# A change to a kernel

A Trainium2 kernel in raw Bass. Each change is traced through the code before it is run; then its result is given, and at the end why.

## The inputs

From the reference program:

~~~python
kernel_name = 'mk_gnn_resnorm_d1_gnn_r8_62d724'
~~~

The reference program's inputs, by name, type and shape:

~~~text
x: float32 [8192, 256]
src: int32 [131072]
dst: int32 [131072]
edge_attr_64: float32 [131072, 64]
L0_gnn_w_e: float32 [64, 256]
L0_gnn_b_e: float32 [256]
L0_gnn_w1: float32 [256, 256]
L0_gnn_b1: float32 [256]
L0_gnn_w2: float32 [256, 256]
L0_gnn_b2: float32 [256]
L0_gnn_bn1_g: float32 [256]
L0_gnn_bn1_b: float32 [256]
L0_gnn_in_w: float32 [768, 256]
L0_gnn_in_b: float32 [768]
L0_gnn_out_w: float32 [256, 256]
L0_gnn_out_b: float32 [256]
L0_gnn_bn2_g: float32 [256]
L0_gnn_bn2_b: float32 [256]
L0_gnn_m_w1: float32 [256, 512]
L0_gnn_m_b1: float32 [512]
L0_gnn_m_w2: float32 [512, 256]
L0_gnn_m_b2: float32 [256]
L0_gnn_bn3_g: float32 [256]
L0_gnn_bn3_b: float32 [256]
~~~

## The kernel

This version passes the check below. Parts that the changes do not touch are left out, as marked.

~~~python
from contextlib import ExitStack
import concourse.bass as bass
from concourse import mybir
fp32 = mybir.dt.float32
f32r = mybir.dt.float32r
i32 = mybir.dt.int32
ALU = mybir.AluOpType
ACT = mybir.ActivationFunctionType
AX = mybir.AxisListType
N, C, E, ED = 8192, 256, 131072, 64
H, NPG = 4, 32
DH = C // H
CC = C // 128
P = 128
TG = 8
GE = TG * P
NG = E // GE
PG = TG // 2
NP = NG * PG
IT = 32
GI = NG // IT
TI = GI * PG // 2
ND = NP // 2
NB = N // IT
NX = 8
NM = 6
NEA = 3
AHEAD = 3
XB = 8
XB_ROWS = N // XB // P
XB_PAIR = 2 * XB * PG + 16
SLACK = 2
BN_SCALE = 1.0 / (1.0 + 1e-5) ** 0.5
LN_EPS = 1e-5
PER = N // NG
V_INB, V_B1, V_B2, V_G1, V_A1, V_OB, V_G2, V_A2, V_MB1, V_MB2, V_G3, V_A3 = (
    0, 6, 8, 10, 12, 14, 16, 18, 20, 24, 26, 28)
NV = 30
NODE_TURNS = 13
LAST_START = ND + 5
NODE_START = [TI * (j + 2) for j in range(IT - 1)] + [LAST_START]
TURNS = LAST_START + NODE_TURNS
def nodes_in(turn):
    return [(j, turn - at) for j, at in enumerate(NODE_START) if 0 <= turn - at < NODE_TURNS]
def heads_in(turn):
    return [(i, turn - TI * i) for i in range(IT) if 0 <= turn - TI * i < 2 * TI]
class Kept:
    pass
def gnn_layer(nc, t, out):
    k = Kept()
    k.t, k.out = t, out
    k.sum_dram = nc.dram_tensor("sum_dram", (N, C), fp32, kind="Internal").ap()
    k.oT_dram = nc.dram_tensor("oT_dram", (IT, P, CC, NB), fp32, kind="Internal").ap()
    k.xb_dram = nc.dram_tensor("xb_dram", (N, C), fp32, kind="Internal").ap()
    with ExitStack() as ctx:
        def sb(name, shape, dt=fp32):
            return ctx.enter_context(nc.sbuf_tensor(name, shape, dt))
        k.bank = [ctx.enter_context(nc.psum_tensor(f"bank{n}", [P, 512], fp32)) for n in range(6)]
        k.EA, k.G = k.bank[0:3], k.bank[3:5]
        k.both = ctx.enter_context(nc.psum_tensor("both", [P, 1024], fp32))
        k.X = [k.both[:, 0:512], k.bank[5], k.both[:, 512:1024]]
        k.aggT = sb("aggT", [P, CC, N])
        k.ident, k.iota = sb("ident", [P, P]), sb("iota", [P, P])
        k.even, k.eps = sb("even", [P, 1]), sb("eps", [P, 1])
        k.vecT = sb("vecT", [P, NV])
# ... lines 66 to 73 left out
        k.be_rows = sb("be_rows", [P, C])
        k.xrow = sb("xrow", [P, 2, XB_ROWS, C])
# ... lines 76 to 78 left out
        k.xg = sb("xg", [P, NX, 2 * C])
        k.ea = sb("ea", [P, NEA, 4 * P])
        k.mh, k.ml = sb("mh", [P, NM, 2 * C], f32r), sb("ml", [P, NM, 2 * C], f32r)
        k.onehot = sb("onehot", [P, 2, TG, P], f32r)
        k.agg = sb("agg", [P, C])
# ... lines 84 to 101 left out
def program(nc, k):
    t, EA, G, X = k.t, k.EA, k.G, k.X
    aggT, ident, vecT, s12 = k.aggT, k.ident, k.vecT, k.s12
    xg, ea, mh, ml, onehot = k.xg, k.ea, k.mh, k.ml, k.onehot
    with ExitStack() as ctx:
        def sem(name):
            return ctx.enter_context(nc.semaphore(name))
# ... lines 109 to 114 left out
        s_xrow = [sem(f"s_x_part_{n}") for n in range(2)]
        s_xadd, s_xbst = sem("s_be_added"), [sem(f"s_xb_stored_{n}") for n in range(2)]
# ... lines 117 to 121 left out
        s_ea = [sem(f"s_edge_attr_{n}") for n in range(NEA)]
        s_xg = [sem(f"s_gathered_{n}") for n in range(NX)]
        s_seedv = sem("s_x_b_e_seeded")
        s_seed, s_prod, s_mh, s_ml = (sem(n) for n in ("s_x_seeded", "s_ea_product", "s_msg_high",
                                                       "s_msg_low"))
        s_seg, s_agg, s_aggT, s_added = (sem(n) for n in (
            "s_pair_summed", "s_agg_copied", "s_agg_transposed", "s_agg_added"))
        s_pre = [sem(f"s_agg_preloaded_{n}") for n in range(2)]
        s_xT = [sem(f"s_xT_loaded_{n}") for n in range(3)]
        s_qc, s_v, s_vc = sem("s_q_k_copied"), sem("s_v"), sem("s_v_copied")
        s_sc, s_dif, s_exp, s_prob, s_soft = (sem(n) for n in (
# ... lines 133 to 139 left out
        s_r, s_st, s_mv, s_log, s_root, s_rs, s_y = (sem(n) for n in (
            "s_row", "s_stats", "s_variance", "s_log_variance", "s_root", "s_rstd_chain", "s_y"))
# ... lines 142 to 148 left out
        def _(sp):
            def load_ea(n):
                if n >= NEA:
                    sp.wait_ge(s_prod, 2 * (n - NEA) + 2)
                sp.dma_start(ea[:, n % NEA, :], t["ea"][n, :, :]).then_inc(s_ea[n % NEA], 16)
            def load_xT(i):
                if i >= 3:
                    sp.wait_ge(s_o, i - 2)
                    sp.wait_ge(s_v, i - 2)
                sp.dma_start(k.xT[:, i % 3, :, :], t["xT"][i, :, :, :]).then_inc(s_xT[i % 3], 16)
            def preload(i):
                if i >= 2:
                    sp.wait_ge(s_pre[i % 2], 16 * (i // 2))
                sp.dma_start(aggT[:, :, i * NB:(i + 1) * NB],
                             t["xT"][i, :, :, :]).then_inc(s_pre[i % 2], 16)
            sp.dma_start(k.srcs[:, 0:8 * TG], t["srcs"][:, 0:8 * TG]).then_inc(s_src, 16)
            sp.dma_start(k.dst_g[:, :], t["dst_g"]).then_inc(s_dstg, 16)
            load_ea(0)
            sp.dma_start(k.dst_p[:, :, :], t["dst_p"]).then_inc(s_dstp, 16)
            sp.dma_start(k.srcs[:, 8 * TG:], t["srcs"][:, 8 * TG:]).then_inc(s_src2, 16)
            load_ea(1)
            load_xT(0)
# ... lines 171 to 174 left out
            def load_part(m):
                if m >= 2:
                    sp.wait_ge(s_xbst[m % 2], 16 * (m // 2))
                sp.dma_start(k.xrow[:, m % 2, :, :], x_parts[m, :, :, :]).then_inc(s_xrow[m % 2], 16)
            for m in range(2):
                load_part(m)
            for turn in range(TURNS):
                i, p = turn // TI, turn % TI
                if turn % 2 == 1 and turn // 2 + 2 < NG:
                    load_ea(turn // 2 + 2)
                m = turn // 4
                if turn % 4 == 3 and m < XB:
                    sp.wait_ge(s_xadd, 2 * m + 2)
                    sp.dma_start(xb_parts[m, :, :, :], k.xrow[:, m % 2, :, :]
                                 ).then_inc(s_xbst[m % 2], 16)
                if turn % 4 == 1 and 2 <= m + 1 < XB:
                    load_part(m + 1)
                if p == 3 and i + AHEAD < IT:
                    preload(i + AHEAD)
                if p == 5 and i + 1 < IT:
                    load_xT(i + 1)
                for h, step in heads_in(turn):
# ... lines 197 to 200 left out
                for j, step in nodes_in(turn):
                    if step == 4:
                        if j == 0:
                            sp.wait_ge(s_scaled, 1)
                        if j >= 2:
                            sp.wait_ge(s_r, j - 1)
                        sp.dma_start(k.xn[:, j % 2, :, :], x_blocks[j, :, :, :]
                                     ).then_inc(s_xn[j % 2], 16)
# ... lines 209 to 212 left out
            def stored():
                for n in range(2):
                    sp.wait_ge(s_out[n], 16 * (IT // 2))
                    sp.wait_ge(s_ost[n], 16 * (IT // 2))
# ... lines 217 to 222 left out
        def _(pool):
# ... lines 224 to 232 left out
            for q in range(NP):
# ... lines 234 to 237 left out
                if q == XB_PAIR:
                    for n in range(2):
                        pool.wait_ge(s_xbst[n], 16 * (XB // 2))
                if NX <= q < XB_PAIR + NX:
                    pool.wait_ge(s_seedv, q - NX + 1)
                if q >= XB_PAIR + NX:
                    pool.wait_ge(s_seed, q - NX + 1 - XB_PAIR)
                for n in range(2):
                    at = 2 * q + n
                    pool.indirect_dma_start(
                        xg[:, q % NX, n * C:(n + 1) * C], None,
                        t["x"] if q < XB_PAIR else k.xb_dram[:, :],
                        bass.IndirectOffsetOnAxis(k.srcs[:, at:at + 1], 0)
                    ).then_inc(s_xg[q % NX], 16)
            with pool.If(pool.value_load(k.bad_i[0:1, 0:1], min_val=0, max_val=1) > 0):
                pool.wait_ge(s_go, 1)
                general_pool(nc, k, g, pool)
        @block.scalar
        def _(act):
            nc.scalar.preload_act_table_set("natural_log_exp_and_others")
            act.dma_start(k.be_rows[:, :], t["be_rows"]).then_inc(s_ber, 16)
            act.dma_start(k.we[:, :], t["we"]).then_inc(s_we, 16)
            act.dma_start(vecT[:, :], t["vec"]).then_inc(s_vec, 16)
# ... lines 261 to 266 left out
            act.dma_start(k.m2[:, :, :], t["m2"]).then_inc(s_m2, 16)
            def seed(q):
                act.wait_ge(s_xg[q % NX], 32 * (q // NX + 1))
                act.wait_ge(s_ml, q - 2)
                nc.scalar.copy(EA[q % 3][:, :], xg[:, q % NX, :]).then_inc(s_seed, 1)
            def high(q):
                act.wait_ge(s_prod, q // 2 + 1)
                nc.scalar.activation(mh[:, q % NM, :], EA[q % 3][:, :], ACT.Relu
                                     ).then_inc(s_mh, 1)
            def copy_agg(n):
                act.wait_ge(s_seg, 4 * n + 4)
                nc.scalar.copy(k.agg[:, :], G[n % 2][:, 0:C]).then_inc(s_agg, 1)
            def biased(to, of, bias, func):
                for c in range(CC):
                    ins = nc.scalar.activation(to[:, c, :], of[:, c * NB:(c + 1) * NB], func,
                                               bias=bias[:, c:c + 1])
                return ins
            def attention(i, step):
                if step == 0:
                    act.wait_ge(s_xT[i % 3], 16 * (i // 3 + 1))
                if step == 4:
                    if i == 0:
                        act.wait_ge(s_vec, 16)
                    biased(k.kT, X[0], vecT[:, V_INB + 2:V_INB + 4], ACT.Identity)
                    biased(k.qT, X[2], vecT[:, V_INB:V_INB + 2], ACT.Identity).then_inc(s_qc, 1)
                if step == 6:
                    act.wait_ge(s_dif, i + 1)
                    nc.scalar.activation(k.ex[:, :, :], k.dif[:, :, :], ACT.Exp,
                                         scale=DH ** -0.5).then_inc(s_exp, 1)
                if step == 9:
                    if i == IT - 1:
                        act.wait_ge(s_v, i + 1)
                    nc.scalar.copy(k.vn[:, :, :].rearrange("p b c -> p (b c)"), X[0][:, :]
                                   ).then_inc(s_vc, 1)
                if step == 11:
                    if i == IT - 1:
                        act.wait_ge(s_av, i + 1)
                    if i >= 2:
                        act.wait_ge(s_ost[i % 2], 16 * (i // 2))
                    nc.scalar.copy(k.oT[:, i % 2, :, :].rearrange("p c n -> p (c n)"), X[1][:, :]
                                   ).then_inc(s_oc, 1)
            def node(j, step):
                A, B, L, M, D = (X[1], X[1], X[1], X[2], X[2]) if j < IT - 1 else (
                    EA[0], EA[1], EA[2], EA[0], EA[1])
                if step == 1:
                    if j >= IT - 2:
                        act.wait_ge(s_p1, j + 1)
                    biased(k.h1, A, vecT[:, V_B1:V_B1 + 2], ACT.Relu).then_inc(s_h1, 1)
                if step == 5:
                    act.wait_ge(s_o, j + 1)
# ... lines 317 to 324 left out
                if step in (7, 8):
                    half = step - 7
                    if j >= IT - 3:
                        act.wait_ge(s_p3, 2 * j + half + 1)
                    biased(k.h2[:, 2 * half:2 * half + 2, :], (L, M)[half],
                           k.mb1[:, 2 * half:2 * half + 2], ACT.Relu).then_inc(s_h2, 1)
                if step == 11:
                    act.wait_ge(s_mv, j + 1)
# ... lines 333 to 338 left out
                                         ).then_inc(s_root, 1)
            for turn in range(TURNS):
                a, b = 2 * turn, 2 * turn + 1
                if XB_PAIR <= a + 2 < NP:
                    seed(a + 2)
                if a < NP:
                    high(a)
                if b < NP:
                    high(b)
                if XB_PAIR <= b + 2 < NP:
                    seed(b + 2)
                if turn % 2 == 1 and 3 <= turn <= 2 * NG + 1:
                    copy_agg(turn // 2 - 1)
                n = turn // 2 + 1
                if turn % 2 == 0 and 2 <= n < NG:
                    act.wait_ge(s_ea[n % NEA], 16 * (n // NEA + 1))
                for i, step in heads_in(turn):
                    attention(i, step)
# ... lines 357 to 362 left out
        def _(dve):
            made = [0]
            def step_of(ins):
                ins.then_inc(s_own, 1)
                made[0] += 1
            def settle():
                dve.wait_ge(s_own, made[0])
            def seed(q):
                dve.wait_ge(s_xg[q % NX], 32 * (q // NX + 1))
                if q < 3:
                    dve.wait_ge(s_set, 1)
                else:
                    dve.wait_ge(s_ml, q - 2)
                nc.vector.tensor_tensor(
                    EA[q % 3][:, :].rearrange("p (t c) -> p t c", c=C),
                    k.be_rows[:, :].unsqueeze(1).to_broadcast([P, 2, C]),
                    xg[:, q % NX, :].rearrange("p (t c) -> p t c", c=C), ALU.add
                ).then_inc(s_seedv, 1)
            lo, hi, base, bad, span, off = (k.lohi[:, n:n + 1] for n in range(6))
            dve.wait_ge(s_ident, 4)
            for n in range(2):
                ins = nc.vector.tensor_copy(G[n][:, 2 * P:3 * P], k.iota[:, :])
            step_of(ins)
            nc.vector.memset(k.eps[:, :], LN_EPS)
            step_of(nc.vector.memset(k.probT[:, :, :], 0.0))
            dve.wait_ge(s_ber, 16)
            for n in range(2):
                ins = nc.vector.tensor_copy(G[n][:, 3 * P:4 * P], k.be_rows[:, n * P:(n + 1) * P])
            step_of(ins)
            seed(0)
            seed(1)
            dve.wait_ge(s_dstg, 16)
            nc.vector.tensor_reduce(hi, k.dst_g[:, :], AX.X, ALU.max)
# ... lines 396 to 420 left out
            def weights(turn):
                if turn == 1:
                    dve.wait_ge(s_gam, 16)
                    dve.wait_ge(s_ow, 16)
                    dve.wait_ge(s_w2, 16)
                    dve.wait_ge(s_m2, 16)
                    for n, (w, blocks) in enumerate(((k.w2, CC), (k.owT, CC), (k.m2, 4))):
                        ins = nc.vector.scalar_tensor_tensor(
                            w[:, :, :], w[:, :, :], BN_SCALE,
                            k.gammas[:, n:n + 1, :].to_broadcast([P, blocks, C]),
                            ALU.mult, ALU.mult)
                    ins.then_inc(s_scaled, 1)
                    dve.wait_ge(s_vec, 16)
                    for n, v in enumerate((V_G1, V_G2, V_G3)):
                        ins = nc.vector.tensor_scalar(s12[:, 2 * n:2 * n + 2], vecT[:, v:v + 2],
                                                      BN_SCALE, None, ALU.mult)
                    step_of(ins)
                if turn == 2:
                    settle()
                    nc.vector.tensor_tensor(s12[:, 6:8], s12[:, 0:2], s12[:, 2:4], ALU.add)
                    nc.vector.tensor_tensor(k.c0[:, :], s12[:, 0:2], vecT[:, V_B2:V_B2 + 2],
                                            ALU.mult)
                    nc.vector.tensor_tensor(k.fold[:, :], s12[:, 2:4], vecT[:, V_OB:V_OB + 2],
                                            ALU.mult)
                    step_of(nc.vector.tensor_tensor(k.c3[:, :], vecT[:, V_A1:V_A1 + 2],
                                                    vecT[:, V_A2:V_A2 + 2], ALU.add))
                    settle()
                    step_of(nc.vector.tensor_tensor(k.c0[:, :], k.c0[:, :], k.fold[:, :], ALU.add))
                    settle()
                    step_of(nc.vector.tensor_tensor(k.c0[:, :], k.c0[:, :], k.c3[:, :], ALU.add))
                    settle()
                    dve.wait_ge(s_fold, 1)
                    nc.vector.tensor_tensor(k.c0[:, :], k.c0[:, :], X[2][:, 0:2], ALU.add
                                            ).then_inc(s_c0, 1)
                    dve.wait_ge(s_c0, 1)
                    step_of(nc.vector.tensor_tensor(k.c3[:, :], k.c0[:, :],
                                                    vecT[:, V_MB2:V_MB2 + 2], ALU.add))
                    settle()
                    step_of(nc.vector.tensor_tensor(k.c3[:, :], k.c3[:, :], s12[:, 4:6], ALU.mult))
                    settle()
                    nc.vector.tensor_tensor(k.c3[:, :], k.c3[:, :], vecT[:, V_A3:V_A3 + 2],
                                            ALU.add)
                if turn == 3:
                    dve.wait_ge(s_mc, 1)
                    nc.vector.tensor_tensor(k.mb1[:, :], X[2][:, 4:8], vecT[:, V_MB1:V_MB1 + 4],
                                            ALU.add).then_inc(s_bias, 1)
            def low(q):
                dve.wait_ge(s_mh, q + 1)
                nc.vector.scalar_tensor_tensor(ml[:, q % NM, :], EA[q % 3][:, :], 0.0,
                                               mh[:, q % NM, :].bitcast(fp32), ALU.max,
                                               ALU.subtract).then_inc(s_ml, 1)
            def add_be(n):
                m, half = n // 2, n % 2
                dve.wait_ge(s_xrow[m % 2], 16 * (m // 2 + 1))
                part = k.xrow[:, m % 2, :, half * P:(half + 1) * P]
                nc.vector.tensor_tensor(
                    part, G[half][:, 3 * P:4 * P].unsqueeze(1).to_broadcast([P, XB_ROWS, P]), part,
                    ALU.add).then_inc(s_xadd, 1)
            def make_onehot(n):
                nc.vector.tensor_tensor(
                    onehot[:, n % 2, :, :],
                    G[n % 2][:, 2 * P:3 * P].unsqueeze(1).to_broadcast([P, TG, P]),
                    k.rel[:, n, :].unsqueeze(2).to_broadcast([P, TG, P]),
                    ALU.is_equal)
            def add_agg(n):
                at = nc.vector.value_load(k.base_i[0:1, n:n + 1], min_val=0, max_val=N - P)
                dve.wait_ge(s_aggT, n + 1)
                if n == NG - 1:
                    dve.wait_ge(s_added, n)
                if n == 0:
                    for m in range(AHEAD - 1):
                        dve.wait_ge(s_pre[m], 16)
                block = n // GI + AHEAD - 1
                if n % GI == 0 and block < IT:
                    dve.wait_ge(s_pre[block % 2], 16 * (block // 2 + 1))
                window = aggT[:, :, bass.ds(at, P)]
                nc.vector.tensor_tensor(window,
                                        G[n % 2][:, 0:C].rearrange("p (c n) -> p c n", n=P),
                                        window, ALU.add).then_inc(s_added, 1)
            def attention(i, step):
                quarter = [slice(n * NPG, (n + 1) * NPG) for n in range(P // NPG)]
                scores = k.both[:, :].rearrange("p (h n) -> p h n", n=P)
                if step == 5:
                    dve.wait_ge(s_sc, i + 1)
                    for g in quarter:
                        ins = nc.vector.tensor_reduce(k.mx[g, :], scores[g, :, g], AX.X, ALU.max)
                    ins.then_inc(s_soft, 1)
                    dve.wait_ge(s_soft, 4 * i + 1)
                    for g in quarter:
                        ins = nc.vector.tensor_tensor(
                            k.dif[g, :, :], scores[g, :, g],
                            k.mx[g, :].unsqueeze(2).to_broadcast([NPG, 2 * H, NPG]), ALU.subtract)
                    ins.then_inc(s_dif, 1)
                if step == 7:
                    if i == IT - 1:
                        dve.wait_ge(s_exp, i + 1)
                    nc.vector.tensor_reduce(k.sm[:, :], k.ex[:, :, :], AX.X, ALU.add
                                            ).then_inc(s_soft, 1)
                    dve.wait_ge(s_soft, 4 * i + 2)
                    nc.vector.reciprocal(k.rs[:, :], k.sm[:, :]).then_inc(s_soft, 1)
                    dve.wait_ge(s_soft, 4 * i + 3)
                    nc.vector.tensor_tensor(k.prob[:, :, :], k.ex[:, :, :],
                                            k.rs[:, :].unsqueeze(2).to_broadcast([P, 2 * H, NPG]),
                                            ALU.mult).then_inc(s_soft, 1)
                    dve.wait_ge(s_soft, 4 * i + 4)
                    for g in quarter:
                        ins = nc.vector.transpose(k.probT[g, :, g], k.prob[g, :, :])
                    ins.then_inc(s_prob, 1)
            def node(j, step):
                B, D = (X[1], X[2]) if j < IT - 1 else (EA[1], EA[1])
# ... lines 531 to 540 left out
                if step == 9:
# ... lines 542 to 545 left out
                    nc.vector.tensor_tensor(k.r[:, :, :].rearrange("p b c -> p (b c)"), D[:, :],
                                            k.xn[:, j % 2, :, :].rearrange("p b c -> p (b c)"),
                                            ALU.add).then_inc(s_r, 1)
                if step == 10:
                    dve.wait_ge(s_r, j + 1)
                    for b in range(2):
                        ins = nc.vector.bn_stats(k.stats[:, b, :], k.r[:, b, :])
# ... lines 553 to 557 left out
                if step == 11:
# ... lines 559 to 563 left out
                    nc.vector.scalar_tensor_tensor(k.fix[:, :], var, LN_EPS, k.fix[:, :],
                                                   ALU.add, ALU.mult).then_inc(s_rs, 1)
                    dve.wait_ge(s_rs, 3 * j + 2)
                    nc.vector.scalar_tensor_tensor(k.rstd[:, :], k.fix[:, :], 1.5, k.root[:, :],
                                                   ALU.add, ALU.mult).then_inc(s_rs, 1)
                    dve.wait_ge(s_rs, 3 * j + 3)
                    for b in range(2):
# ... lines 571 to 575 left out
            make_onehot(0)
            for turn in range(TURNS):
                a, b = 2 * turn, 2 * turn + 1
                if a + 2 < XB_PAIR:
                    seed(a + 2)
                if a < NP:
                    low(a)
                if b < NP:
                    low(b)
                if b + 2 < XB_PAIR:
                    seed(b + 2)
                n = turn // 2
                if turn % 2 == 0 and n >= 1:
                    if 2 <= n < NG + 2:
                        add_agg(n - 2)
                    if n < 2 * XB:
                        add_be(n)
                    if n < NG:
                        make_onehot(n)
                if turn < TI:
# ... lines 596 to 604 left out
        def _(pe):
            def product(to, blocks, stationary, moving, start=True, stop=True):
                for c in range(blocks):
                    ins = nc.tensor.matmul(to, stationary(c), moving(c),
                                           start=start and c == 0, stop=stop and c == blocks - 1)
                return ins
# ... lines 611 to 620 left out
            pe.wait_ge(s_we, 16)
            def products(d):
                n, h = d // 2, d % 2
                if h == 0 and n < 2:
                    pe.wait_ge(s_ea[n], 16)
                if 2 * d < XB_PAIR:
                    pe.wait_ge(s_seedv, 2 * d + 2)
                else:
                    pe.wait_ge(s_seed, 2 * d + 2 - XB_PAIR)
                for two in range(2):
                    for pair in range(2):
                        rows = slice(pair * ED, (pair + 1) * ED)
                        at = (2 * h + two) * P
                        ins = nc.tensor.matmul(EA[(2 * d + pair) % 3][:, two * C:(two + 1) * C],
                                               ea[rows, n % NEA, at:at + P], k.we[rows, :],
                                               start=False, stop=True,
                                               skip_group_check=True)
                ins.then_inc(s_prod, 1)
            def sum_pair(q):
                n, j = q // PG, q % PG
                if q == NP - 4:
                    pe.wait_ge(s_ml, NP)
                for two in range(2):
                    for half in (mh, ml):
                        ins = nc.tensor.matmul(G[n % 2][:, 0:C], onehot[:, n % 2, 2 * j + two, :],
                                               half[:, q % NM, two * C:(two + 1) * C],
                                               start=j == 0 and two == 0 and half is mh,
                                               stop=j == PG - 1 and two == 1 and half is ml)
                ins.then_inc(s_seg, 1)
            def transpose_agg(n):
                pe.wait_ge(s_agg, n + 1)
                for c in range(CC):
                    ins = nc.tensor.transpose(G[n % 2][:, c * P:(c + 1) * P],
                                              k.agg[:, c * P:(c + 1) * P], ident[:, :])
                ins.then_inc(s_aggT, 1)
            def weights(turn):
                if turn == 2:
                    pe.wait_ge(s_scaled, 1)
                    pe.wait_ge(s_vec, 16)
                    for b in range(CC):
                        ins = product(X[2][:, b:b + 1], CC,
                                      lambda c: k.owT[:, c, b * P:(b + 1) * P],
                                      lambda c: vecT[:, V_INB + 4 + c:V_INB + 5 + c])
                    ins.then_inc(s_fold, 1)
                if turn == 3:
                    pe.wait_ge(s_c0, 1)
                    pe.wait_ge(s_m1, 16)
                    for b in range(4):
                        ins = product(X[2][:, 4 + b:5 + b], CC,
                                      lambda c: k.m1[:, c, b * P:(b + 1) * P],
                                      lambda c: k.c0[:, c:c + 1])
                    ins.then_inc(s_mc, 1)
            def attention(i, step):
                xT = k.xT[:, i % 3, :, :]
                if step in (2, 3):
                    for n, b in ((1, 0),) if step == 2 else ((1, 1), (0, 0), (0, 1)):
                        if i == 0 and step == 2:
                            pe.wait_ge(s_in, 16)
                        if i >= 1 and step == 2:
                            pe.wait_ge(s_vc, i)
                        if i == 0 and n == 0 and b == 0:
                            pe.wait_ge(s_bias, 1)
                        o = n * C + b * P
                        product((X[2], X[0])[n][:, b * NB:(b + 1) * NB], CC,
                                lambda c: k.iwT[:, c, o:o + P], lambda c: xT[:, c, :])
                if step == 5:
                    pe.wait_ge(s_qc, i + 1)
                    for b in range(2):
                        row = slice(b * P, (b + 1) * P)
                        for h in range(H):
                            at, c = DH * (h % 2), h // 2
                            col = (2 * b + c) * P
                            ins = nc.tensor.matmul(X[2 * (h % 2)][:, col:col + P],
                                                   k.qT[at:at + DH, c, row], k.kT[at:at + DH, c, row],
                                                   start=True, stop=True)
                    ins.then_inc(s_sc, 1)
                if step in (7, 8):
                    b = step - 7
                    if i == IT - 1 and b == 0:
                        pe.wait_ge(s_dif, i + 1)
                    ins = product(X[0][:, b * C:(b + 1) * C], CC,
                                  lambda c: xT[:, c, b * P:(b + 1) * P],
                                  lambda c: k.iwT[:, c, 2 * C:3 * C])
                    if b == 1:
                        ins.then_inc(s_v, 1)
                if step == 10:
                    if i == IT - 1:
                        pe.wait_ge(s_prob, i + 1)
                    if i >= 1:
                        pe.wait_ge(s_h1, i)
                    pe.wait_ge(s_vc, i + 1)
                    for b in range(2):
                        for h in range(H):
                            at, col = DH * (h % 2), h // 2 * NB + b * P
                            ins = nc.tensor.matmul(X[1][at:at + DH, col:col + P],
                                                   k.vn[:, b, h * DH:(h + 1) * DH],
                                                   k.probT[:, H * (h % 2) + 2 * b + h // 2, :],
                                                   start=True, stop=True)
                    ins.then_inc(s_av, 1)
            def node(j, step):
                A, B, L, M, D = (X[1], X[1], X[1], X[2], X[2]) if j < IT - 1 else (
                    EA[0], EA[1], EA[2], EA[0], EA[1])
                if step == 0:
                    if j == 0:
                        pe.wait_ge(s_w1, 16)
                    if j >= 1:
                        pe.wait_ge(s_h2, 2 * min(j, IT - 2) - 1)
                    if j >= IT - 2:
                        pe.wait_ge(s_added, min(GI * (j + 1) + SLACK, NG))
                    for b in range(CC):
                        ins = product(A[:, b * NB:(b + 1) * NB], CC,
                                      lambda c: k.w1[:, c, b * P:(b + 1) * P],
                                      lambda c: aggT[:, c, j * NB:(j + 1) * NB])
                    ins.then_inc(s_p1, 1)
                if step == 4:
                    if j >= IT - 2:
                        pe.wait_ge(s_h1, j + 1)
                    pe.wait_ge(s_oc, min(j + 2, IT))
                    for b in range(CC):
                        to = B[:, b * NB:(b + 1) * NB]
# ... lines 741 to 744 left out
                    ins.then_inc(s_p2, 1)
                if step in (6, 7):
                    half = step - 6
                    if j >= IT - 2 and half == 0:
                        pe.wait_ge(s_o, j + 1)
                    if j >= IT - 2 and half == 1:
                        pe.wait_ge(s_r, IT - 2)
                        pe.wait_ge(s_dif, IT)
                    for b in range(2):
# ... lines 754 to 770 left out
            for turn in range(TURNS):
                if turn < ND:
                    products(turn)
                if 2 <= turn < ND + 2:
                    sum_pair(2 * turn - 4)
                    sum_pair(2 * turn - 3)
                if turn % 2 == 0 and 4 <= turn < 2 * NG + 4:
                    transpose_agg(turn // 2 - 2)
                if turn < TI:
# ... lines 780 to 787 left out
class General:
    TILES, BLOCKS = E // P, N // P
# ... lines 790 to 796 left out
        self.turn, self.block, self.blockT, self.placed, self.wl = (sem(n) for n in (
            "s_general_turn", "s_block_loaded", "s_block_transposed", "s_block_placed",
            "s_we_rows"))
# ... lines 800 to 805 left out
    def buffers(k):
        b = Kept()
        rows = k.xg
        b.rows_x, b.rows_s, b.msg = rows[:, 0, 0:C], rows[:, 0, C:2 * C], rows[:, 1, 0:C]
        b.block_rows, b.we = rows[:, 1, C:2 * C], rows[:, 2, 0:C]
        b.same, b.same_low = rows[:, 2, C:C + P], rows[:, 2, C + P:C + 2 * P]
        b.below, b.feat, b.featT = rows[:, 3, 0:P], rows[:, 3, P:P + ED], rows[:, 3, 2 * P:3 * P]
        b.dst_f, b.to_f, b.earlier = (rows[:, 4, n:n + 1] for n in range(3))
        b.src_i, b.dst_i, b.to_i = (k.dst_g[:, n:n + 1] for n in range(3))
        return b
def general_sync(nc, k, g, sp):
# ... lines 817 to 822 left out
    sp.dma_start(b.we[0:ED, :], t["we"][0:ED, :]).then_inc(g.we, 16)
    sp.dma_start(b.we[ED:ED + 1, :], t["be_rows"][0:1, :]).then_inc(g.we, 16)
    with sp.Fori(0, g.TILES) as n:
        sp.wait_ge(g.free, n + 1)
# ... lines 827 to 870 left out
def general_scalar(nc, k, g, act):
    b, X = General.buffers(k), k.X
    with act.Fori(0, g.TILES) as n:
        act.wait_ge(g.T, n + 1)
        nc.scalar.copy(b.featT[0:ED, :], k.bank[0][0:ED, 0:P]).then_inc(g.featT, 1)
    with act.Fori(0, IT) as j:
        act.wait_ge(g.p1, j + 1)
# ... lines 878 to 896 left out
def general_vector(nc, k, g, dve):
    b, X, bank = General.buffers(k), k.X, k.bank
# ... lines 899 to 902 left out
    with dve.Fori(0, g.TILES) as n:
# ... lines 904 to 920 left out
        dve.wait_ge(g.x, 16 * n + 16)
        nc.vector.tensor_tensor(b.msg, bank[2][:, 0:C], b.rows_x, ALU.add).then_inc(g.msg, 1)
        dve.wait_ge(g.msg, 2 * n + 1)
        nc.vector.tensor_scalar(b.msg, b.msg, 0.0, None, ALU.max).then_inc(g.msg, 1)
        dve.wait_ge(g.sum, n + 1)
        dve.wait_ge(g.rows, 16 * n + 16)
        nc.vector.tensor_tensor(b.rows_s, bank[3][:, 0:C], b.rows_s, ALU.add).then_inc(g.new, 1)
    dve.sem_inc(g.placed, 1)
    with dve.Fori(0, g.BLOCKS) as n:
# ... lines 930 to 971 left out
def general_tensor(nc, k, g, pe):
    b, X, bank, ident = General.buffers(k), k.X, k.bank, k.ident
    pe.wait_ge(g.we, 32)
    pe.wait_ge(g.wl, 2)
    with pe.Fori(0, g.TILES) as n:
        pe.wait_ge(g.dst, n + 1)
        nc.tensor.transpose(bank[1][:, 0:P], b.dst_f.to_broadcast([P, P]), ident[:, :])
        nc.tensor.transpose(bank[0][0:ED, 0:P], b.feat, ident[:, :]).then_inc(g.T, 1)
        pe.wait_ge(g.featT, n + 1)
        nc.tensor.matmul(bank[2][:, 0:C], b.featT, b.we, start=True, stop=True
                         ).then_inc(g.prod, 1)
        pe.wait_ge(g.msg, 2 * n + 2)
        nc.tensor.matmul(bank[3][:, 0:C], b.same, b.msg, start=True, stop=True).then_inc(g.sum, 1)
    with pe.Fori(0, g.BLOCKS) as n:
        pe.wait_ge(g.block, 16 * n + 16)
# ... lines 987 to 991 left out
    def product(to, blocks, stationary, moving, start=True, stop=True):
        for c in range(blocks):
            ins = nc.tensor.matmul(to, stationary(c), moving(c), start=start and c == 0,
                                   stop=stop and c == blocks - 1)
        return ins
# ... lines 997 to 1031 left out
def kernel(**inputs):
# ... lines 1033 to 1036 left out
    def w(name):
        return np.asarray(inputs["L0_gnn_" + name])
    def by_row(a):
        return a.reshape(-1, P, a.shape[-1]).transpose(1, 0, 2)
# ... lines 1041 to 1060 left out
    for name, a in laid.items():
        a = np.ascontiguousarray(a)
        arrays[f"in_{name}_dram"] = a
        t[name] = nc.dram_tensor(f"in_{name}_dram", a.shape, _mybir.dt.from_np(a.dtype),
                                 kind="ExternalInput").ap()
    out = nc.dram_tensor("out_0_dram", (N, C), fp32, kind="ExternalOutput").ap()
# ... lines 1067 to 1070 left out
~~~

## The check

Each version is built for the chip and then run in the instruction-level simulator with its race detector on. The run must end, and the outputs must be finite and agree with the reference within bounds. A version can fail by a data race, a semaphore race, a deadlock, NaN or inf, wrong values, a read of memory that it has not written, or a refusal by the build. The simulator fills memory that was never written with NaN and refuses most reads of bytes that still belong to an earlier tile. The race detector takes semaphore waits and drains, with what follows from them, as order. Queue order serves between TensorE's matmuls and transposes, except in the row-tile case below; on another engine it does not order a compute instruction's write after an earlier compute instruction's read, whatever the distance. It also counts as data races, when nothing orders them, two engines on one PSUM bank and 32-partition quadrant, reads included; two matmuls from different row tiles of one tiling mode into one bank and quadrant; and two Pool instructions in which different Q7 cores both read or both write the same 16 partitions, the cores being counted from each operand's start partition. A wait on an engine's compute instruction covers its earlier compute instructions. Most reads of SBUF or PSUM bytes last written under another tensor's name are refused, padding included.

## Change 1, to the kernel above

~~~diff
--- before.py
+++ after.py
@@ -40,6 +40,7 @@
 LAST_START = ND + 5
 NODE_START = [TI * (j + 2) for j in range(IT - 1)] + [LAST_START]
 TURNS = LAST_START + NODE_TURNS
+EA_PE = XB_PAIR // PG + 1
 def nodes_in(turn):
     return [(j, turn - at) for j, at in enumerate(NODE_START) if 0 <= turn - at < NODE_TURNS]
 def heads_in(turn):
@@ -56,7 +57,7 @@
         def sb(name, shape, dt=fp32):
             return ctx.enter_context(nc.sbuf_tensor(name, shape, dt))
         k.bank = [ctx.enter_context(nc.psum_tensor(f"bank{n}", [P, 512], fp32)) for n in range(6)]
-        k.EA, k.G = k.bank[0:3], k.bank[3:5]
+        k.EA, k.G = k.bank[0:4], [k.bank[4][:, n * C:(n + 1) * C] for n in range(2)]
         k.both = ctx.enter_context(nc.psum_tensor("both", [P, 1024], fp32))
         k.X = [k.both[:, 0:512], k.bank[5], k.both[:, 512:1024]]
         k.aggT = sb("aggT", [P, CC, N])
@@ -126,6 +127,7 @@
                                                        "s_msg_low"))
         s_seg, s_agg, s_aggT, s_added = (sem(n) for n in (
             "s_pair_summed", "s_agg_copied", "s_agg_transposed", "s_agg_added"))
+        s_oh = sem("s_onehot_made")
         s_pre = [sem(f"s_agg_preloaded_{n}") for n in range(2)]
         s_xT = [sem(f"s_xT_loaded_{n}") for n in range(3)]
         s_qc, s_v, s_vc = sem("s_q_k_copied"), sem("s_v"), sem("s_v_copied")
@@ -267,23 +269,21 @@
             act.dma_start(k.m2[:, :, :], t["m2"]).then_inc(s_m2, 16)
             def seed(q):
                 act.wait_ge(s_xg[q % NX], 32 * (q // NX + 1))
-                act.wait_ge(s_ml, q - 2)
-                nc.scalar.copy(EA[q % 3][:, :], xg[:, q % NX, :]).then_inc(s_seed, 1)
+                act.wait_ge(s_ml, q - 3)
+                nc.scalar.copy(EA[q % 4][:, :], xg[:, q % NX, :]).then_inc(s_seed, 1)
             def high(q):
                 act.wait_ge(s_prod, q // 2 + 1)
-                nc.scalar.activation(mh[:, q % NM, :], EA[q % 3][:, :], ACT.Relu
+                nc.scalar.activation(mh[:, q % NM, :], EA[q % 4][:, :], ACT.Relu
                                      ).then_inc(s_mh, 1)
             def copy_agg(n):
                 act.wait_ge(s_seg, 4 * n + 4)
-                nc.scalar.copy(k.agg[:, :], G[n % 2][:, 0:C]).then_inc(s_agg, 1)
+                nc.scalar.copy(k.agg[:, :], G[n % 2][:, :]).then_inc(s_agg, 1)
             def biased(to, of, bias, func):
                 for c in range(CC):
                     ins = nc.scalar.activation(to[:, c, :], of[:, c * NB:(c + 1) * NB], func,
                                                bias=bias[:, c:c + 1])
                 return ins
             def attention(i, step):
-                if step == 0:
-                    act.wait_ge(s_xT[i % 3], 16 * (i // 3 + 1))
                 if step == 4:
                     if i == 0:
                         act.wait_ge(s_vec, 16)
@@ -339,18 +339,16 @@
                                          ).then_inc(s_root, 1)
             for turn in range(TURNS):
                 a, b = 2 * turn, 2 * turn + 1
-                if XB_PAIR <= a + 2 < NP:
-                    seed(a + 2)
-                if a < NP:
-                    high(a)
-                if b < NP:
-                    high(b)
-                if XB_PAIR <= b + 2 < NP:
-                    seed(b + 2)
+                for q in (a + 2, b + 2):
+                    if XB_PAIR <= q < NP:
+                        seed(q)
+                for q in (a, b):
+                    if q < NP:
+                        high(q)
                 if turn % 2 == 1 and 3 <= turn <= 2 * NG + 1:
                     copy_agg(turn // 2 - 1)
                 n = turn // 2 + 1
-                if turn % 2 == 0 and 2 <= n < NG:
+                if turn % 2 == 0 and EA_PE <= n < NG:
                     act.wait_ge(s_ea[n % NEA], 16 * (n // NEA + 1))
                 for i, step in heads_in(turn):
                     attention(i, step)
@@ -369,26 +367,20 @@
                 dve.wait_ge(s_own, made[0])
             def seed(q):
                 dve.wait_ge(s_xg[q % NX], 32 * (q // NX + 1))
-                if q < 3:
+                if q < 4:
                     dve.wait_ge(s_set, 1)
                 else:
-                    dve.wait_ge(s_ml, q - 2)
+                    dve.wait_ge(s_ml, q - 3)
                 nc.vector.tensor_tensor(
-                    EA[q % 3][:, :].rearrange("p (t c) -> p t c", c=C),
+                    EA[q % 4][:, :].rearrange("p (t c) -> p t c", c=C),
                     k.be_rows[:, :].unsqueeze(1).to_broadcast([P, 2, C]),
                     xg[:, q % NX, :].rearrange("p (t c) -> p t c", c=C), ALU.add
                 ).then_inc(s_seedv, 1)
             lo, hi, base, bad, span, off = (k.lohi[:, n:n + 1] for n in range(6))
             dve.wait_ge(s_ident, 4)
-            for n in range(2):
-                ins = nc.vector.tensor_copy(G[n][:, 2 * P:3 * P], k.iota[:, :])
-            step_of(ins)
             nc.vector.memset(k.eps[:, :], LN_EPS)
             step_of(nc.vector.memset(k.probT[:, :, :], 0.0))
             dve.wait_ge(s_ber, 16)
-            for n in range(2):
-                ins = nc.vector.tensor_copy(G[n][:, 3 * P:4 * P], k.be_rows[:, n * P:(n + 1) * P])
-            step_of(ins)
             seed(0)
             seed(1)
             dve.wait_ge(s_dstg, 16)
@@ -466,7 +458,7 @@
                                             ALU.add).then_inc(s_bias, 1)
             def low(q):
                 dve.wait_ge(s_mh, q + 1)
-                nc.vector.scalar_tensor_tensor(ml[:, q % NM, :], EA[q % 3][:, :], 0.0,
+                nc.vector.scalar_tensor_tensor(ml[:, q % NM, :], EA[q % 4][:, :], 0.0,
                                                mh[:, q % NM, :].bitcast(fp32), ALU.max,
                                                ALU.subtract).then_inc(s_ml, 1)
             def add_be(n):
@@ -474,14 +466,15 @@
                 dve.wait_ge(s_xrow[m % 2], 16 * (m // 2 + 1))
                 part = k.xrow[:, m % 2, :, half * P:(half + 1) * P]
                 nc.vector.tensor_tensor(
-                    part, G[half][:, 3 * P:4 * P].unsqueeze(1).to_broadcast([P, XB_ROWS, P]), part,
+                    part,
+                    k.be_rows[:, half * P:(half + 1) * P].unsqueeze(1).to_broadcast([P, XB_ROWS, P]), part,
                     ALU.add).then_inc(s_xadd, 1)
             def make_onehot(n):
                 nc.vector.tensor_tensor(
                     onehot[:, n % 2, :, :],
-                    G[n % 2][:, 2 * P:3 * P].unsqueeze(1).to_broadcast([P, TG, P]),
+                    k.iota[:, :].unsqueeze(1).to_broadcast([P, TG, P]),
                     k.rel[:, n, :].unsqueeze(2).to_broadcast([P, TG, P]),
-                    ALU.is_equal)
+                    ALU.is_equal).then_inc(s_oh, 1)
             def add_agg(n):
                 at = nc.vector.value_load(k.base_i[0:1, n:n + 1], min_val=0, max_val=N - P)
                 dve.wait_ge(s_aggT, n + 1)
@@ -495,7 +488,7 @@
                     dve.wait_ge(s_pre[block % 2], 16 * (block // 2 + 1))
                 window = aggT[:, :, bass.ds(at, P)]
                 nc.vector.tensor_tensor(window,
-                                        G[n % 2][:, 0:C].rearrange("p (c n) -> p c n", n=P),
+                                        G[n % 2][:, :].rearrange("p (c n) -> p c n", n=P),
                                         window, ALU.add).then_inc(s_added, 1)
             def attention(i, step):
                 quarter = [slice(n * NPG, (n + 1) * NPG) for n in range(P // NPG)]
@@ -576,14 +569,12 @@
             make_onehot(0)
             for turn in range(TURNS):
                 a, b = 2 * turn, 2 * turn + 1
-                if a + 2 < XB_PAIR:
-                    seed(a + 2)
-                if a < NP:
-                    low(a)
-                if b < NP:
-                    low(b)
-                if b + 2 < XB_PAIR:
-                    seed(b + 2)
+                for q in (a + 2, b + 2):
+                    if q < XB_PAIR:
+                        seed(q)
+                for q in (a, b):
+                    if q < NP:
+                        low(q)
                 n = turn // 2
                 if turn % 2 == 0 and n >= 1:
                     if 2 <= n < NG + 2:
@@ -621,8 +612,8 @@
             pe.wait_ge(s_we, 16)
             def products(d):
                 n, h = d // 2, d % 2
-                if h == 0 and n < 2:
-                    pe.wait_ge(s_ea[n], 16)
+                if h == 0 and n < EA_PE:
+                    pe.wait_ge(s_ea[n % NEA], 16 * (n // NEA + 1))
                 if 2 * d < XB_PAIR:
                     pe.wait_ge(s_seedv, 2 * d + 2)
                 else:
@@ -631,18 +622,20 @@
                     for pair in range(2):
                         rows = slice(pair * ED, (pair + 1) * ED)
                         at = (2 * h + two) * P
-                        ins = nc.tensor.matmul(EA[(2 * d + pair) % 3][:, two * C:(two + 1) * C],
+                        ins = nc.tensor.matmul(EA[(2 * d + pair) % 4][:, two * C:(two + 1) * C],
                                                ea[rows, n % NEA, at:at + P], k.we[rows, :],
                                                start=False, stop=True,
                                                skip_group_check=True)
                 ins.then_inc(s_prod, 1)
             def sum_pair(q):
                 n, j = q // PG, q % PG
+                if j == 0:
+                    pe.wait_ge(s_oh, n + 1)
                 if q == NP - 4:
                     pe.wait_ge(s_ml, NP)
                 for two in range(2):
                     for half in (mh, ml):
-                        ins = nc.tensor.matmul(G[n % 2][:, 0:C], onehot[:, n % 2, 2 * j + two, :],
+                        ins = nc.tensor.matmul(G[n % 2][:, :], onehot[:, n % 2, 2 * j + two, :],
                                                half[:, q % NM, two * C:(two + 1) * C],
                                                start=j == 0 and two == 0 and half is mh,
                                                stop=j == PG - 1 and two == 1 and half is ml)
@@ -673,6 +666,10 @@
             def attention(i, step):
                 xT = k.xT[:, i % 3, :, :]
                 if step in (2, 3):
+                    if step == 2:
+                        pe.wait_ge(s_xT[i % 3], 16 * (i // 3 + 1))
+                    if step == 3 and i >= 3:
+                        pe.wait_ge(s_r, i - 2)
                     for n, b in ((1, 0),) if step == 2 else ((1, 1), (0, 0), (0, 1)):
                         if i == 0 and step == 2:
                             pe.wait_ge(s_in, 16)
@@ -696,7 +693,7 @@
                     ins.then_inc(s_sc, 1)
                 if step in (7, 8):
                     b = step - 7
-                    if i == IT - 1 and b == 0:
+                    if b == 0:
                         pe.wait_ge(s_dif, i + 1)
                     ins = product(X[0][:, b * C:(b + 1) * C], CC,
                                   lambda c: xT[:, c, b * P:(b + 1) * P],
@@ -725,8 +722,7 @@
                         pe.wait_ge(s_w1, 16)
                     if j >= 1:
                         pe.wait_ge(s_h2, 2 * min(j, IT - 2) - 1)
-                    if j >= IT - 2:
-                        pe.wait_ge(s_added, min(GI * (j + 1) + SLACK, NG))
+                    pe.wait_ge(s_added, min(GI * (j + 1) + SLACK, NG))
                     for b in range(CC):
                         ins = product(A[:, b * NB:(b + 1) * NB], CC,
                                       lambda c: k.w1[:, c, b * P:(b + 1) * P],
@@ -745,7 +741,7 @@
                     ins.then_inc(s_p2, 1)
                 if step in (6, 7):
                     half = step - 6
-                    if j >= IT - 2 and half == 0:
+                    if half == 0:
                         pe.wait_ge(s_o, j + 1)
                     if j >= IT - 2 and half == 1:
                         pe.wait_ge(s_r, IT - 2)
~~~

### Trace

1. The hunks, in order.
 - Constants: `EA_PE = XB_PAIR // PG + 1` is added.
 - PSUM: `EA` becomes `bank[0:4]`. `G` becomes two 256-column halves of `bank[4]`, where it had been banks 3 and 4.
 - New semaphore `s_oh`.
 - Scalar: `seed`, `high` and `copy_agg` use `q % 4` and the new `G`. The `s_xT` wait leaves step 0. Both seeds now come before both highs. The `s_ea` wait starts at `EA_PE`.
 - Vector: `seed` and `low` use `q % 4`. The copies of `iota` and `be_rows` into `G` go, and `add_be` and `make_onehot` read SBUF. `make_onehot` increments `s_oh`. `add_agg` reads the new `G`. Seeds move ahead of lows.
 - Tensor: `products` waits `s_ea` for n < `EA_PE`. `sum_pair` waits `s_oh`. Attention gains waits on `s_xT`, `s_r` and `s_dif`, and node gains waits on `s_added` and `s_o`.

2. Constants. NG = 131072/1024 = 128, PG = 4, NP = 512, GI = 4, TI = 8, ND = 256. XB_PAIR = 2·8·4 + 16 = 80, so EA_PE = 21. Groups 0 to 20 get their `s_ea` wait on TensorE. Group 21 is used from d = 42 (q = 84, 85). There `pe.wait_ge(s_seed, 2 * d + 2 - XB_PAIR)` needs seed(85), which ScalarE issues in turn 41. ScalarE waits `s_ea` for n = 21 at the end of turn 40, so the load is covered.

3. EA ring of four. Is a bank reseeded too early? seed(q) waits `s_ml` ≥ q-3, which means low(q-4) is done, and low(q-4) is the last reader of slot q % 4. For q = 4 it waits 1, that is low(0). TensorE writes that slot between seed and high, under `s_seed` or `s_seedv` and then `s_prod`. Four banks and a distance of four agree. Whether the left-out TensorE setup sets the has_written bits for `bank3` as well is not printed.

4. Does moving the seeds earlier deadlock? In ScalarE turn T the last seed is q = 2T+3 and needs `s_ml` ≥ 2T, so low(2T-1) in VectorE turn T-1. That needs high(2T-1), in ScalarE turn T-1. The seeds' dependency goes back one turn. VectorE's early seeds wait on their own lows of turn T-1. No cycle appears.

5. `make_onehot` reads `k.iota` and `add_be` reads `k.be_rows`. VectorE waits `s_ident` ≥ 4 and `s_ber` ≥ 16 before either. Both are SBUF tensors of the expected [P, 128] and [P, 256] shapes, broadcast as legal VectorE inputs.

6. Group schedule on `G`. TensorE runs `sum_pair(2 * turn - 4)` and the next in each turn, so group n is summed in turns 2n+2 and 2n+3. ScalarE runs `copy_agg(n)` in turn 2n+3. TensorE runs `transpose_agg(n)` in turn 2n+4, after that turn's `sum_pair(4n+4)` and `sum_pair(4n+5)`, which belong to group n+1. VectorE runs `add_agg(n)` in turn 2n+4.

7. Before the change, groups n and n+1 lay in different banks. Now G[0] is columns 0-255 and G[1] columns 256-511 of `bank4`, on all four quadrants. The Trainium skill's PSUM page says that a TensorE write and a ScalarE or VectorE read in one bank and quadrant collide even at disjoint columns. The question is whether `copy_agg(n)` is ordered against `sum_pair(4n+4)`.

8. Trip n = 0. `copy_agg(0)` waits `s_seg` ≥ 4 in ScalarE turn 3 and reads `bank4` columns 0-255. TensorE turn 4 first runs products(4), waiting `s_seedv` ≥ 10, that is seed(9) on VectorE.
 - seed(9) is in VectorE turn 3, and waits `s_ml` ≥ 6.
 - low(5) is the sixth low. It waits `s_mh` ≥ 6, which is high(5) in ScalarE turn 2, before `copy_agg(0)`.
 - `sum_pair(4)` then waits `s_oh` ≥ 2. `make_onehot(1)` is in VectorE turn 2 and depends on nothing of ScalarE turn 3.
 So no printed wait on the way from products(4) to `sum_pair(4)` covers `copy_agg(0)`. The `s_agg` ≥ 1 wait stands in `transpose_agg(0)`, behind both `sum_pair(4)` and `sum_pair(5)`.

9. Could attention close this indirectly? Head 0 is at step 3 in TensorE turn 3, with the products of `X[2]` and `X[0]`. Its printed waits there are `s_bias`, for i = 0, and those lie on VectorE and on weights. `s_bias` follows `s_mc`, which TensorE increments itself in turn 3. VectorE's part is the turn 3 `weights`, with no ScalarE turn 3 increment printed on its way. Step 5's `s_qc` comes only in turn 5. The lines left out of the TensorE turn loop sit in the weights call area and cannot be read.

10. A middle trip, n = 30, where ScalarE does the seeding. `copy_agg(30)` is in ScalarE turn 63. TensorE turn 64 runs products(64), which waits for seed(129). ScalarE turn 63 issues seeds 128 and 129, then highs 126 and 127, and only then `copy_agg(30)`. The seed increment therefore precedes the copy. `s_oh` ≥ 32 comes from `make_onehot(31)` in VectorE turn 62. Turn 63 is step 15 of head 6 and step 7 of head 7; step 7 waits `s_dif`, from VectorE step 5 in turn 61. Again nothing orders `sum_pair(124)` after the read.

11. The VectorE reader has the same gap. `add_agg(30)` in VectorE turn 64 reads G[0] after `s_aggT` ≥ 31. TensorE turn 65 then runs `sum_pair(126)` into G[1] of the same bank. products(65) waits seed(131), in ScalarE turn 64, which waits `s_ml` ≥ 128, the low(127) of VectorE turn 63. `s_oh` is not waited at j = 2. `add_agg(30)` is not covered.

12. There is a value hazard as well. `transpose_agg(n)` writes into `bank4` between `sum_pair(4n+5)` and `sum_pair(4n+6)`. If the transpose carries `first_mm`, it clears the bits of the whole 2 KiB bank. The later matmuls of group n+1, with `start` false, would then overwrite their partial sums instead of adding. The transpose's flag is not printed. The collision comes earlier than any output comparison.

13. The remaining added waits.
 - `s_xT` at step 2 moves a load wait onto TensorE, the reader; the load is issued at p = 5 of the previous block.
 - `s_r` ≥ i-2 at step 3 needs node i-3 step 9, VectorE turn 8(i-1)+9 = 8i+1, before 8i+3.
 - `s_dif` at step 7 comes from VectorE step 5.
 - `s_added` for node j needs 4j+6 additions. `add_agg(4j+5)` is in VectorE turn 8j+14, before TensorE turn 8j+16.
 - `s_o` at step 6 is already awaited by ScalarE at step 5.
 - `s_oh` for group n comes from VectorE turn 2n, where `add_agg(n-2)` needs `transpose_agg(n-2)` of TensorE turn 2n; the waiting sum is in turn 2n+2.
 None of these closes a cycle.

14. Weighing. The sharing of `bank4` is met first, around turn 4. There ScalarE's `copy_agg(0)` and TensorE's `sum_pair(4)` touch one bank on all quadrants with no wait between them, and this recurs in nearly every group, with VectorE's `add_agg` as a second party. On a chip, wrong sums from cleared bits would show only at the end. The forecast is a reported PSUM bank conflict, a data race.

Verdict before the run: it fails with a data race (chance of passing: 4 in 100).

### Result

The version failed with a data race.

~~~text
PsumBankConflict: PSUM bank conflict (core 0): PE WRITE(bank4) and the earlier Activation READ(bank4) both use PSUM bank 4, partitions 0-31, and nothing orders them: the earlier instruction is Activation instruction #19 and engine PE is only synchronized with Activation instructions through #18.
Prior Instruction I-4443 : ACT TensorCopy wait:S[s_pair_summed]>=4 out=[dt.float32@agg_set:[[256, 128], [1, 256]]] in=[dt.float32@bank4_set:[[512, 128], [1, 256]]]  update:S[s_agg_copied]++1
Current Instruction I-12894 :  PE Matmult wait:S[s_onehot_made]>=2 out=[dt.float32@bank4_set+256:[[512, 128], [1, 256]]] in=[dt.float32r@mh_set+2048:[[3072, 128], [1, 256]], dt.float32r@onehot_set+1024:[[2048, 128], [1, 128]]] start_tensor_calc=True stop_tensor_calc=False tile_size=(128, 128) tile_position=(0, 0) 
~~~

## Trying a fix

Step 8: ACT #19 is `copy_agg(0)`; PE's Matmult at `bank4`+256 is `sum_pair(4)`, waiting only `s_onehot_made` ≥ 2. Steps 11 and 12 add `add_agg` and the transpose. Repair: transpose before the next group's sums, which then wait `s_added`; no ninth bank exists for G.

~~~diff
--- before.py
+++ after.py
@@ -632,4 +632,6 @@
                 if j == 0:
                     pe.wait_ge(s_oh, n + 1)
+                    if n >= 1:
+                        pe.wait_ge(s_added, n)
                 if q == NP - 4:
                     pe.wait_ge(s_ml, NP)
@@ -768,9 +770,9 @@
                 if turn < ND:
                     products(turn)
+                if turn % 2 == 0 and 4 <= turn < 2 * NG + 4:
+                    transpose_agg(turn // 2 - 2)
                 if 2 <= turn < ND + 2:
                     sum_pair(2 * turn - 4)
                     sum_pair(2 * turn - 3)
-                if turn % 2 == 0 and 4 <= turn < 2 * NG + 4:
-                    transpose_agg(turn // 2 - 2)
                 if turn < TI:
                     weights(turn)
~~~

Sum, copy, transpose and add now take `bank4` strictly in turn, and no transpose falls inside an open accumulation group. In turn 2n+4, `add_agg(n)` needs highs fed by `products(2n+4)`, already issued, so no cycle appears. The `s_oh` increments stay ordered. The main risk is setup in left-out lines: `bank3` may lack its has_written bits, which would give wrong values. A pass is more likely than not. Chance of passing: 73 in 100.

The patched version passed the check.

The run confirms that the two edits together pass the check; the patched version was not run on a chip. The patch cures the fault: every reader of `bank4` now finishes before the next group's sums. It keeps the four EA banks and gives up the overlap of group n+1's sums with the copy, transpose and add of group n. Neither edit was tested alone, but by the code the added wait needs the new transpose order. In the old order `sum_pair(4n)` would wait `s_added` ≥ n for `add_agg(n-1)`, which waits for `transpose_agg(n-1)`, and that stands behind `sum_pair(4n)` in TensorE's own queue: a deadlock.

## Why change 1 failed

The PSUM page of the Trainium skill and the check state the rule: two engines in one bank and quadrant need an order between them, reads included, even at disjoint columns. In the first kernel groups n and n+1 lay in banks 3 and 4, so this overlap was harmless.

A chip would be harmed if the accesses overlap: the skill page reports `PSUM_COLLISION` and wrong reads (not run).

The trace in hindsight. Steps 7 and 8 decided it, naming the exact pair in the message.

Step 9 is false in "with no ScalarE turn 3 increment printed on its way". VectorE's turn 3 `weights` stands in the `if turn < TI` part, after low(6) and low(7). Those wait `s_mh` ≥ 7 and 8, and high(6) and high(7) are ScalarE turn 3 instructions. The `s_bias` wait thus likely orders PE through high(7), just before `copy_agg(0)`, which fits #18 against #19. The conclusion stands. The call itself is left out.

Step 12 rests on an unprinted transpose flag, and the results do not settle it. The patched version runs `transpose_agg(n)` between whole group sums, so that hazard does not remain. Step 11's `add_agg` gap is closed by the `s_added` wait at the start of each group after the first.

To carry over. When two accumulators that sat in separate PSUM banks are packed into halves of one bank, check that every access to one half, read or write, is ordered against every other engine's accesses to the other half on the same 32-partition quadrants; disjoint columns give no protection.
